# A change to a kernel

A Trainium2 kernel in raw Bass. Each change is traced through the code before it is run; then its result is given, and at the end why.

## The inputs

From the reference program:

~~~python
kernel_name = 'mk_adaln_ffn_d2_seqx_r8_19e266'
~~~

The reference program's inputs, by name, type and shape:

~~~text
x: float32 [16, 128, 128]
fside_BxSxS_0: float32 [16, 128, 128]
itok_B_18_1004: int32 [16]
itok_B_0_2: int32 [16]
L0_cond_Wq: float32 [128, 128]
L0_cond_bq: float32 [128]
L0_cond_Wk: float32 [128, 128]
L0_cond_bk: float32 [128]
L0_cond_Wv: float32 [128, 128]
L0_cond_bv: float32 [128]
L0_cond_Wo: float32 [128, 128]
L0_cond_bo: float32 [128]
L0_cond_b_prev: float32 [1, 1, 128]
L0_cond_b_self: float32 [1, 1, 128]
L0_ffn_gate_w: float32 [128, 24]
L0_ffn_gate_b: float32 [24]
L0_ffn_w1: float32 [24, 128, 512]
L0_ffn_b1: float32 [24, 512]
L0_ffn_w2: float32 [24, 512, 128]
L0_ffn_b2: float32 [24, 128]
L1_cond_W1: float32 [128, 32]
L1_cond_b1: float32 [32]
L1_cond_v: float32 [32]
L1_ffn_gate_w: float32 [8, 128]
L1_ffn_w_gate: float32 [8, 128, 176]
L1_ffn_w_up: float32 [8, 128, 176]
L1_ffn_w_down: float32 [8, 176, 128]
L1_ffn_sw_gate: float32 [128, 352]
L1_ffn_sw_up: float32 [128, 352]
L1_ffn_sw_down: float32 [352, 128]
~~~

## The kernel

This version passes the check below. Parts that the changes do not touch are left out, as marked.

~~~python
from contextlib import ExitStack
import concourse.bass as bass
from concourse import mybir
ALU = mybir.AluOpType
ACT = mybir.ActivationFunctionType
AX_X = mybir.AxisListType.X
F32 = mybir.dt.float32
BF16 = mybir.dt.bfloat16
I32 = mybir.dt.int32
U32 = mybir.dt.uint32
P = 128
B = 16
# ... lines 13 to 27 left out
EXTRA_MIN = B * 2 - E0
EXTRA_MAX = B * 2
EXTRA = EXTRA_MAX + 1
YROWS = B * P * 2 + 1
# ... lines 32 to 44 stand in the diff
YS1 = B * P * 2
A1 = 32
ROUTE_SCALE = 2.5
BLK = 4
NB = B // BLK
W = BLK * P
def attention_moe_kernel(nc, a, out, xs0_dram, ys_dram, xs1_dram, ys1_dram):
    ctx = ExitStack()
    with ctx:
        def sb(name, shape, dt=F32):
            return ctx.enter_context(nc.sbuf_tensor(name, shape, dt))
        def bank(name):
            return ctx.enter_context(nc.psum_tensor(name, [P, 512], F32))
        def sem(name):
            return ctx.enter_context(nc.semaphore(name))
        banks = [bank(f"bank{i}") for i in range(8)]
        ident = sb("ident", [P, P])
        identb = sb("identb", [P, P], BF16)
        before = sb("before", [P, P], BF16)
# ... lines 64 to 71 left out
        ints = sb("ints", [P, 2 * B], I32)
# ... lines 73 to 99 left out
        bv_col, b1_col = (rest_w[:, 3 * P + 2 * E0 + n:3 * P + 2 * E0 + n + 1] for n in range(2))
        cbias = sb("cbias", [P, 3])
        second_w = sb("second_w", [P, A1 + E1 + 2 * FS + P])
        w1c = second_w[:, 0:A1]
# ... lines 104 to 110 stand in the diff
        xfT = [sb(f"xfT{i}", [P, 2 * P]) for i in range(2)]
        kA = sb("kA", [P, P])
        qb, prod = (sb(n, [P, P]) for n in ("qb", "prod"))
        valid = poolbias
# ... lines 115 to 144 left out
        held = sb("held", [P, E0])
# ... lines 146 to 154 left out
        nti = sb("nti", [P, E0], I32)
# ... lines 156 to 165 left out
        round_words = sb("round_words", [1, EXTRA_MAX // RING], I32)
        offset_words = sb("offset_words", [1, EXTRA_MAX // 2], I32)
# ... lines 168 to 172 left out
        order_words = sb("order_words", [1, E0 // RING], I32)
# ... lines 174 to 177 left out
        rounds = sb("rounds", [P, 2], I32)
# ... lines 179 to 221 left out
        nti1 = sb("nti1", [P, NB, E1], I32)
# ... lines 223 to 227 left out
        table1 = sb("table1", [P, 2])
        most1 = sb("most1", [P, NB - 1])
        upto1 = sb("upto1", [P, NB - 1, E1])
# ... lines 231 to 251 stand in the diff
        pool_const = sem("pool_const")
        dve_const = sem("dve_const")
        cb_in_ps = sem("cb_in_ps")
# ... lines 255 to 348 left out
        gu_in_ps = sem("gu_in_ps")
        silu_done = sem("silu_done")
        hsh_ready = sem("hsh_ready")
# ... lines 352 to 370 stand in the diff
        ob_out = sem("ob_out")
        table1_ready = sem("table1_ready")
        table1_in_ps = sem("table1_in_ps")
        bounds1_ready = sem("bounds1_ready")
        psT = banks[0:2]
        psA = banks[2:4]
        psY, psZ, psX, psO = banks[4:8]
# ... lines 378 to 389 left out
        ps_chain, ps_rows = banks[4:6], banks[6:8]
        ps_gate, ps_up = (banks[0], banks[2]), (banks[1], banks[3])
# ... lines 392 to 408 left out
        def round_word(eng, n):
            return eng.value_load(round_words[0:1, bass.ds(n, 1)], min_val=0, max_val=32 ** RING - 1)
        def of_round(word, r):
            return clamped((word // 32 ** r) % 32, E0 - 1)
        def order_word(eng, n):
            return eng.value_load(order_words[0:1, n:n + 1], min_val=0, max_val=64 ** RING - 1)
# ... lines 415 to 418 left out
        def _(sp):
# ... lines 420 to 430 left out
            sp.dma_start(xs0_dram.rearrange("(e m p) d -> m p e d", p=P, m=RUNS0)[0], fill[:, :].unsqueeze(1).broadcast_to([P, E0, RW])).then_inc(firsts_filled, 16)
# ... lines 432 to 434 left out
            sp.dma_start(wgu1[:, :, :], a["wgu1"].rearrange("d (e f) -> d e f", e=E1)).then_inc(w_l1, 16)
# ... lines 436 to 443 left out
            sp.dma_start(b2_all, a["L0_ffn_b2"].unsqueeze(0).broadcast_to([P, E0, P])).then_inc(biases_in, 16)
            sp.wait_ge(pool_const, ALL_CONSTS)
            xs1_t = xs1_dram.rearrange("(g m p) d -> g p m d", p=P, m=FILL_TILES)
            for i in range(LOADS, B):
                load(i)
                keep_w2(2 * (i - 4))
                sp.dma_start(xs1_t[i - LOADS], fill[:, :].unsqueeze(1).broadcast_to([P, FILL_TILES, RW])).then_inc(filled, 16)
# ... lines 451 to 455 left out
            def load_w1(r, e):
                sp.dma_start(w1[r][:, :], w1_d[bass.ds(e, 1)].rearrange("o d f -> (o d) f")).then_inc(tile_in[r], 16)
# ... lines 458 to 464 left out
            for n in range(E0 // RING):
                if n > 0:
                    word = order_word(sp, n)
                for r in ring:
# ... lines 469 to 473 left out
                    sp.dma_start(xt[r][:, :], xs0_m[bass.ds(e * RUNS0, 1)].rearrange("o p d -> (o p) d")).then_inc(xt_in[r], 16)
# ... lines 475 to 479 left out
            nr = sp.value_load(rounds[0:1, 0:1], min_val=EXTRA_MIN // RING, max_val=EXTRA_MAX // RING)
            whole = sp.value_load(rounds[0:1, 1:2], min_val=16 * E0 // RING, max_val=16 * (E0 + EXTRA_MAX) // RING)
            with sp.Fori(0, nr) as n:
                experts = round_word(sp, n)
                offsets = [sp.value_load(offset_words[0:1, bass.ds(2 * n + h, 1)], min_val=0, max_val=2048 ** 2 - 1) for h in range(2)]
                for r in ring:
                    j = RING * n + r
                    e = of_round(experts, r)
                    row = clamped((offsets[r // 2] // 2048 ** (r % 2)) % 2048, (B - 1) * P)
                    sp.wait_ge(xT_ready, E0 - RING + 1 + j)
                    sp.dma_start(xt[r][:, :], xs0_dram[bass.ds(e * REGION0 + row, P), :]).then_inc(xt_in[r], 16)
# ... lines 491 to 508 left out
            for j in range(TILES1):
                r, n = j % RING1, j // RING1
                if j % 3 == 0:
                    word = sp.value_load(place1[0:1, j // 3:j // 3 + 1], min_val=0, max_val=256 ** 3 - 1)
                if n > 0:
                    sp.wait_ge(y1_sent[r], 16 * n)
                m = clamped((word // 256 ** (j % 3)) % 256, XS_TILES - 1)
                sp.dma_start(xt1[r][:, :], xs1_j[bass.ds(m, 1)].rearrange("o p d -> (o p) d")).then_inc(xt1_in[r], 16)
# ... lines 517 to 519 left out
            sp.wait_ge(bounds1_ready, 1)
            for k in range(NB - 1):
                bound = sp.value_load(bounds1[0:1, k:k + 1], min_val=BLK * 2, max_val=TILES1)
                for r in range(RING1):
# ... lines 524 to 530 stand in the diff
                sp.dma_start(out[BLK * k:BLK * (k + 1)].rearrange("b t d -> t b d"), yy[k][:, :, 0, :]).then_inc(ob_out, 16)
            sp.wait_ge(ob_out, 16 * NB)
        @block.gpsimd
        def _(pool):
# ... lines 535 to 543 left out
            done(g.memset(ident[:, :], 0.0))
            done(select(ident[:, :], ALU.not_equal, [[-1, P]], 0, 1, 1.0))
# ... lines 546 to 551 left out
            done(g.tensor_copy(identb[:, :], ident[:, :]))
# ... lines 553 to 562 left out
            def second_layer_constants(i):
# ... lines 564 to 570 left out
                if i == 1:
# ... lines 572 to 579 left out
                    for t in range(8):
                        done(g.memset(pow8[0:1, t:t + 1], float(8 ** t)))
# ... lines 582 to 586 left out
            def expand(b):
# ... lines 588 to 591 left out
                if b > 0:
                    pool.wait_ge(kA_ready, b + 1)
                    g.tensor_tensor(kexp[b % 2], kA[:, :].unsqueeze(1).broadcast_to([P, NG, P]),
                                    rowmask[:, :].unsqueeze(2).broadcast_to([P, NG, P]), ALU.mult).then_inc(kexp_ready, 1)
                pool.wait_ge(qb_ready, b + 1)
                g.tensor_tensor(qexp[b % 2][:, 0:NJ, :], qb[:, :].unsqueeze(1).broadcast_to([P, NJ, P]),
                                headmask[:, :].unsqueeze(2).broadcast_to([P, NJ, P]), ALU.mult).then_inc(qexp_pool, 1)
            def send_tokens(b):
# ... lines 600 to 605 left out
                for k in range(2):
                    g.indirect_dma_start(xs0_dram, bass.IndirectOffsetOnAxis(ap=slots[:, b, k:k + 1], axis=0),
# ... lines 608 to 620 left out
            def send_results(at, r):
                g.indirect_dma_start(ys_dram, bass.IndirectOffsetOnAxis(ap=at, axis=0), yb[r][:, :], None,
# ... lines 623 to 629 left out
            nr = pool.value_load(rounds[0:1, 0:1], min_val=EXTRA_MIN // RING, max_val=EXTRA_MAX // RING)
            g.tensor_copy(row_r[0][:, :], idx[:, E0:E0 + 1]).then_inc(copied, 1)
            with pool.Fori(0, nr) as n:
                for r in ring:
# ... lines 634 to 640 left out
                    g.tensor_copy(row_r[q][:, :], idx[:, bass.ds(j + E0 + 1, 1)]).then_inc(copied, 1)
            def send_rows(k):
# ... lines 643 to 645 left out
                for t in range(BLK):
                    b = BLK * k + t
                    for s in range(2):
                        g.indirect_dma_start(xs1_dram, bass.IndirectOffsetOnAxis(ap=places1[:, b, s:s + 1], axis=0),
                                             rows[s][:, b, :], None).then_inc(rows_sent, 16)
            add_residual(2)
            add_residual(3)
            for k in range(NB):
# ... lines 654 to 660 stand in the diff
        @block.tensor
        def _(pe):
            pe.wait_ge(w_att, 16 * 2)
# ... lines 664 to 675 left out
            def turned_weights(b, g):
# ... lines 677 to 680 left out
                for j in range(NJ):
                    m = pe.transpose(psT[g % 2][:, j * P:(j + 1) * P], ps[g % 2][:, j, :], ident[:, :])
# ... lines 683 to 697 left out
            for i in range(1, STEPS):
# ... lines 699 to 726 left out
                if i == EARLY + 6:
                    pe.wait_ge(order_found, 1)
                    pe.transpose(ps_order, first_e[0:E0, 0:1], ident[0:E0, 0:E0])
# ... lines 730 to 746 left out
                if m is not None:
# ... lines 748 to 751 left out
                if active(i, 4):
# ... lines 753 to 758 left out
                    pe.transpose(ps_att, att[i % 2][:, :], ident[:, :]).then_inc(att_in_ps, 1)
# ... lines 760 to 771 left out
                if active(i, 3):
                    pe.wait_ge(oT_ready, i - 2)
                    for h in range(2):
                        m = pe.transpose(ps_o[:, h * P:(h + 1) * P], oT[:, h * P:(h + 1) * P], ident[:, :])
                if m is not None:
# ... lines 777 to 781 left out
            def transpose_tile(j, r, n):
                pe.wait_ge(xt_in[r], 16 * (n + 1))
                pe.transpose(banks[5 - r % 2][:, 0:P], xt[r][:, 0:P], ident[:, :]).then_inc(xT_in_ps, 1)
            def up(j, r, n, first):
                pe.wait_ge(tile_in[r], 16 * (n + 1))
                pe.wait_ge(xT_ready, j + 1)
                for c in range(C0):
                    if not first:
                        pe.wait_ge(gelu_done, C0 * (j - 1) + (c + 1))
                    pe.matmul(banks[c][:, 0:P], w1[r][:, c * P:(c + 1) * P], xT[r % 2][:, :], start=True, stop=True).then_inc(hid_in_ps, 1)
            def down(j, r, w2):
                for c in range(C0):
                    pe.wait_ge(gelu_done, C0 * j + (c + 1))
                    m = pe.matmul(banks[6 + r % 2][:, 0:P], hT[r % 2][:, c, :], w2(c), start=(c == 0), stop=(c == C0 - 1))
                m.then_inc(t_in_ps, 1)
            def w2_ordered(j):
                e = of_order(words0[j // RING], j % RING)
                return lambda c: w2_all[:, bass.ds(e, 1), c * P:(c + 1) * P].rearrange("p o d -> p (o d)")
# ... lines 800 to 804 left out
            for j in range(E0):
                up(j, j % RING, j // RING, j == 0)
# ... lines 807 to 811 left out
                if j == TABLE_TILE:
                    pe.wait_ge(table_ready, 1)
                    pe.wait_ge(y_ready, TABLE_TILE - 1)
                    for n in range(2):
                        pe.transpose(banks[7][0:1, n * P:(n + 1) * P], table[:, n:n + 1], ident[:, :])
                    pe.matmul(banks[7][:, 2 * P:3 * P], onesb[:, :], spread[:, :], start=True, stop=True).then_inc(table_in_ps, 1)
# ... lines 818 to 823 left out
            nr = pe.value_load(rounds[0:1, 0:1], min_val=EXTRA_MIN // RING, max_val=EXTRA_MAX // RING)
            first_extra = E0 // RING
            def extra(j, r, n):
                up(E0 + j, r, n + first_extra, False)
# ... lines 828 to 841 left out
            def turn_x2(k):
# ... lines 843 to 845 left out
                for t in range(BLK):
                    m = pe.transpose(ps_chain[k % 2][:, t * P:(t + 1) * P], x2[:, BLK * k + t, :], ident[:, :])
                m.then_inc(x2T_in_ps, 1)
            def hidden(k):
                pe.wait_ge(x2T_ready, k + 1)
                pe.matmul(ps_chain[k % 2][0:A1, :], w1c, x2T[k % 2], start=True, stop=True).then_inc(th_in_ps, 1)
            def scores_along(k):
                pe.wait_ge(th_done, k + 1)
                pe.matmul(ps_chain[k % 2][:, :], vB, th[:, :], start=True, stop=True).then_inc(bend_in_ps, 1)
            def turn_weights(k):
                pe.wait_ge(pn_ready, k + 1)
                for t in range(BLK):
                    m = pe.transpose(ps_chain[k % 2][:, t * P:(t + 1) * P], pn[:, t, :], ident[:, :])
                m.then_inc(pn_in_ps, 1)
            def pooled_turned(k):
                pe.wait_ge(pnT_ready, k + 1)
                for t in range(BLK):
                    m = pe.matmul(ps_chain[k % 2][:, t * P:(t + 1) * P], x2[:, BLK * k + t, :], pnT[:, t * P:(t + 1) * P], start=True, stop=True)
# ... lines 864 to 871 left out
            def logits(k):
                pe.wait_ge(plT_ready, k + 1)
                for t in range(BLK):
                    m = pe.matmul(ps_chain[k % 2][:, t * E1:(t + 1) * E1], plT[k][:, t * P:(t + 1) * P], gate1T, start=True, stop=True)
                m.then_inc(lg1_in_ps, 1)
            def ranks(k):
                d = ps_chain[k % 2]
# ... lines 879 to 881 left out
                pe.matmul(d[:, r0 + E1:2 * r0 + E1], onesb[:, :], pickb[:, 0, :].unsqueeze(1).broadcast_to([P, BLK, E1]), start=True, stop=False)
                pe.matmul(d[:, r0 + E1:2 * r0], before[:, :], pickb[:, 1:, :].rearrange("p b e -> p (b e)"), start=False, stop=False)
                for t in range(1, BLK):
                    m = pe.matmul(d[:, r0 + (t + 1) * E1:2 * r0 + E1], onesb[:, :], pickb[:, t, :].unsqueeze(1).broadcast_to([P, BLK - t, E1]),
# ... lines 886 to 903 left out
            def turn_table():
                pe.wait_ge(table1_ready, 1)
                for n in range(2):
                    m = pe.transpose(ps_chain[0][0:1, n * P:(n + 1) * P], table1[:, n:n + 1], ident[:, :])
# ... lines 908 to 953 left out
            shared(3, 0)
            turn_table()
            shared_down(2)
# ... lines 957 to 963 stand in the diff
                return (words[j // 8] // 8 ** (j % 8)) % 8
            def turn_tile1(j):
                r = j % RING1
                pe.wait_ge(xt1_in[r], 16 * (j // RING1 + 1))
                if j >= 2:
# ... lines 969 to 1005 stand in the diff
        def _(act):
            s = nc.scalar
            act.wait_ge(pool_const, 2)
            s.activation(gelu_warm[:, :], ident[:, 0:1], ACT.Exp)
# ... lines 1010 to 1018 left out
            def keep_turned(b, g):
# ... lines 1020 to 1023 left out
                s.activation(pT[g % 2][:, :], psT[g % 2][:, :], ACT.Identity).then_inc(pT_ready, 1)
            for i in range(1, STEPS):
# ... lines 1026 to 1032 left out
                if active(i, 1):
# ... lines 1034 to 1038 left out
                    s.activation(v32[(i - 1) % 3][:, :, 0:VW], ps_v1, ACT.Identity, scale=keymask[:, i - 1:i]).then_inc(v_ready, 1)
                keep_turned(i - 3, 3)
                weights(i - 2, 1)
                if active(i, 1):
# ... lines 1043 to 1047 left out
                    s.activation(qb[:, :], ps_q, ACT.Identity, bias=cbias[:, 2:3]).then_inc(qb_ready, 1)
                keep_turned(i - 2, 0)
                if active(i, 3):
                    act.wait_ge(pv_done, 4 * (i - 2))
                    atleast(act, mid_in_ps, i - 1)
                    s.activation(oT, psO[:, 0:2 * P], ACT.Identity).then_inc(oT_ready, 1)
                if active(i, 4):
# ... lines 1055 to 1058 left out
                    s.activation(attT[i % 2][:, :], ps_att, ACT.Identity, bias=bv_col).then_inc(attT_ready, 1)
# ... lines 1060 to 1065 left out
            def gelu_tile(j, r, first):
                for c in range(C0):
# ... lines 1068 to 1070 left out
                    s.activation(hT[r % 2][:, c, :], banks[c][:, 0:P], ACT.Gelu,
# ... lines 1072 to 1075 left out
            nr = act.value_load(rounds[0:1, 0:1], min_val=EXTRA_MIN // RING, max_val=EXTRA_MAX // RING)
# ... lines 1077 to 1079 left out
            def keep_x2T(k):
# ... lines 1081 to 1083 left out
                s.activation(x2T[k % 2], ps_chain[k % 2][:, :], ACT.Identity).then_inc(x2T_ready, 1)
            def tanhs(k):
# ... lines 1086 to 1088 left out
                s.activation(th[:, :], ps_chain[k % 2][0:A1, :], ACT.Tanh, bias=b1_col[0:A1]).then_inc(th_done, 1)
# ... lines 1090 to 1096 left out
            def keep_pnT(k):
# ... lines 1098 to 1101 left out
                s.activation(pnT, ps_chain[k % 2][:, :], ACT.Identity).then_inc(pnT_ready, 1)
            def keep_plT(k):
                act.wait_ge(pl_in_ps, k + 1)
                s.activation(plT[k], ps_chain[k % 2][:, :], ACT.Identity).then_inc(plT_ready, 1)
            def keep_rows(k):
                act.wait_ge(ro_in_ps, k + 1)
                for r in rows:
                    m = s.activation(r[:, BLK * k:BLK * (k + 1), 0:P], ps_rows[k % 2][:, :].rearrange("p (b d) -> p b d", b=BLK), ACT.Identity)
# ... lines 1110 to 1115 left out
            def silus(k, c):
# ... lines 1117 to 1120 left out
                s.activation(sg[n % 2][0:m, :], ps_gate[n % 2][0:m, :], ACT.Silu).then_inc(silu_done, 1)
# ... lines 1122 to 1155 left out
            route_exps(3)
            silus(2, 1)
            silus(2, 2)
# ... lines 1159 to 1175 stand in the diff
            class Chain:
                def __init__(self, s, per):
                    self.s, self.per, self.k, self.base = s, per, 0, 0
# ... lines 1179 to 1184 left out
                def link(self, ins):
                    self.add(ins)
                    dve.wait_ge(self.s, self.base + self.k)
# ... lines 1188 to 1201 left out
            cc.link(v.tensor_reduce(rowmask[:, :], ind[:, :].rearrange("p (g j) -> p g j", g=NG), AX_X, ALU.add))
            v.tensor_scalar(rowmask[:, :], rowmask[:, :], 0.0, None, ALU.is_gt).then_inc(rows_masked, 1)
            def valid_keys(b):
                cc.add(v.tensor_tensor(valid[:, b:b + 2, :], iota_k[:, :].unsqueeze(1).broadcast_to([P, 2, P]),
                                       lens[:, b:b + 2].unsqueeze(2).broadcast_to([P, 2, P]), ALU.is_lt))
            valid_keys(0)
            cc.add(v.tensor_reduce(headmask[:, :], ind[:, :].rearrange("p (g j) -> p j g", g=NG), AX_X, ALU.add))
# ... lines 1209 to 1228 left out
            def below_maximum(b, g):
# ... lines 1230 to 1237 left out
                cm.link(v.tensor_reduce(ofg(mx), view, AX_X, ALU.max, negate=True))
                v.tensor_tensor(ofg(ntop), ofg(mx), ofg(nself[b % 2]), ALU.min).then_inc(top_ready, 1)
            def attended(i):
# ... lines 1241 to 1253 left out
                if active(i, 3):
                    cn.join()
                    atleast(dve, att_in_ps, b - 1)
                    v.tensor_tensor(hd(att[b % 2][:, :]), hd(t2[:, :]), rec[:, :].unsqueeze(2).broadcast_to([P, H, DH]), ALU.mult).then_inc(att_ready, 1)
            def pick_stages(b):
# ... lines 1259 to 1264 left out
                cl.link(v.tensor_tensor(onehot[:, b, :, :], iota_e[:, :].unsqueeze(1).broadcast_to([P, 2, E0]),
                                        topf[:, :].unsqueeze(2).broadcast_to([P, 2, E0]), ALU.is_equal))
                v.tensor_tensor(picked[b % 2][:, :], onehot[:, b, 0, :], onehot[:, b, 1, :], ALU.add).then_inc(picks_ready, 1)
            co = Chain(chain_o, 20)
            def find_order():
# ... lines 1270 to 1282 left out
                co.link(v.tensor_reduce(first_e[:, :], sel_e[:, :], AX_X, ALU.add))
                v.tensor_tensor(first_e[:, :], first_e[:, :], late_e[:, :], ALU.add).then_inc(order_found, 1)
            def pack_order():
                by_round = lambda t: t.rearrange("p (n r) -> p n r", r=RING)
                co.link(v.tensor_tensor(by_round(packed_e[:, :]), by_round(ps_order), pow64[:, :].unsqueeze(1).broadcast_to([1, E0 // RING, RING]), ALU.mult))
                co.link(v.tensor_reduce(wordf_e[:, :], by_round(packed_e[:, :]), AX_X, ALU.add))
                v.tensor_copy(order_words[:, :], wordf_e[:, :]).then_inc(order_ready, 1)
            for i in range(1, STEPS):
# ... lines 1291 to 1298 left out
                if active(i, 3):
                    b = i - 3
                    dve.wait_ge(ws_ready, b + 1)
                    v.tensor_tensor(hd(t1[:, :]), hd(ps_vs[b % 2]), ws[b % 2][:, :].unsqueeze(2).broadcast_to([P, H, DH]), ALU.mult).then_inc(t1_ready, 1)
# ... lines 1303 to 1323 left out
                if active(i, 5):
                    v.tensor_tensor(rows_all[:, :, i - 5, 0:P], ps_a[:, 0:P].unsqueeze(1).broadcast_to([P, 2, P]),
                                    biasB[:, 0:P].unsqueeze(1).broadcast_to([P, 2, P]), ALU.add).then_inc(a_ready, 1)
# ... lines 1327 to 1332 left out
                if i == 1:
                    dve.wait_ge(rows_masked, 1)
                    dve.wait_ge(kA_ready, 1)
                    v.tensor_tensor(kexp[0], kA[:, :].unsqueeze(1).broadcast_to([P, NG, P]),
                                    rowmask[:, :].unsqueeze(2).broadcast_to([P, NG, P]), ALU.mult).then_inc(kexp_ready, 1)
                below_maximum(i - 2, 2)
                if active(i, 6):
                    cr.join()
                    cr.link(v.tensor_tensor(rsel[:, :, :], onehot[:, i - 6, :, :], rank[:, :].unsqueeze(1).broadcast_to([P, 2, E0]), ALU.mult))
                    v.tensor_reduce(slotf[:, i - 6, :], rsel[:, :, :], AX_X, ALU.add).then_inc(slots_ready, 1)
# ... lines 1343 to 1395 left out
            def take_xT(j, r, n, known):
# ... lines 1397 to 1407 left out
                v.tensor_copy(xT[r % 2][:, :], banks[5 - r % 2][:, 0:P]).then_inc(xT_ready, 1)
            def take_y(j, r, n, b2):
                dve.wait_ge(t_in_ps, j + 1)
                atleast(dve, y_out[r], 16 * n)
                v.tensor_tensor(yb[r][:, :], banks[6 + r % 2][:, 0:P], b2, ALU.add).then_inc(y_ready, 1)
# ... lines 1413 to 1441 left out
            along = lambda t, k: t[:, BLK * k:BLK * (k + 1)].unsqueeze(2).broadcast_to([P, BLK, P])
# ... lines 1443 to 1473 left out
            nr = dve.value_load(rounds[0:1, 0:1], min_val=EXTRA_MIN // RING, max_val=EXTRA_MAX // RING)
# ... lines 1475 to 1477 left out
            def keep_weights(word, r):
                e = of_round(word, r)
                v.tensor_copy(w2_r[r], w2_all[:, bass.ds(e, 1), :].rearrange("p o f -> p (o f)")).then_inc(weights_kept, 1)
                v.tensor_copy(b2_r[r], b2_all[:, bass.ds(e, 1), :].rearrange("p o d -> p (o d)")).then_inc(weights_kept, 1)
# ... lines 1482 to 1486 left out
            word = dve.value_load(round_words[0:1, 0:1], min_val=0, max_val=32 ** RING - 1)
# ... lines 1488 to 1518 left out
            def bend(k):
# ... lines 1520 to 1523 left out
                cx.link(v.tensor_tensor(ms[:, :, :], ps_chain[k % 2][:, :].rearrange("p (b l) -> p b l", b=BLK), poolbias[:, blk, :], ALU.add))
                v.tensor_reduce(nm[:, :], ms[:, :, :], AX_X, ALU.max, negate=True).then_inc(bend_ready, 1)
            def weigh(k):
# ... lines 1527 to 1532 left out
                v.tensor_tensor(pn[:, :, :], pe_[:, :, :], rs_[:, :].unsqueeze(2).broadcast_to([P, BLK, P]), ALU.mult).then_inc(pn_ready, 1)
            def choose(k):
# ... lines 1535 to 1538 left out
                cx.link(v.tensor_copy(l8[:, :, :].rearrange("p b e -> p (b e)"), ps_chain[k % 2][:, 0:BLK * E1]))
# ... lines 1540 to 1548 left out
                for n in range(2):
                    cx.add(v.tensor_tensor(oh1[:, :, n, :], iota_e[:, 0:E1].unsqueeze(1).broadcast_to([P, BLK, E1]),
# ... lines 1551 to 1553 left out
            def find_places(k):
                r0, d = BLK * E1, ps_chain[k % 2]
                dve.wait_ge(rank1_in_ps, k + 1)
                cx.link(v.tensor_tensor(rank1[:, :, :], d[:, r0:2 * r0].rearrange("p (b e) -> p b e", b=BLK),
                                        held1[:, k, :].unsqueeze(1).broadcast_to([P, BLK, E1]), ALU.add))
# ... lines 1559 to 1562 left out
                cx.link(v.tensor_reduce(placef1[:, :], rsel1[:, :, :, :].rearrange("p b k e -> p (b k) e"), AX_X, ALU.add))
                v.tensor_copy(places1[:, BLK * k:BLK * (k + 1), :].rearrange("p b k -> p (b k)"), placef1[:, :]).then_inc(places_ready, 1)
            def route_gates(k):
                dve.wait_ge(e_done, k + 1)
                blk = slice(BLK * k, BLK * (k + 1))
                cx.add(v.tensor_reduce(z8[:, :], e10[:, :, 0:E1], AX_X, ALU.add))
# ... lines 1569 to 1587 left out
            def order_tiles(part):
                levels, tiles = iota_k[:, 1:LEVELS1 + 1], ntf1[:, NB - 1, :]
                if part == 0:
                    cx.link(v.scalar_tensor_tensor(out=nti1[:, :, :], in0=held1[:, 1:, :], scalar=float(P - 1),
                                                   in1=region1[:, :].unsqueeze(1).broadcast_to([P, NB, E1]), op0=ALU.add, op1=ALU.subtract))
                    cx.link(v.tensor_scalar(nti1[:, :, :], nti1[:, :, :], 7, None, ALU.arith_shift_right))
                    cx.link(v.tensor_copy(ntf1[:, :, :], nti1[:, :, :]))
                    cx.link(v.tensor_tensor(under_level[:, :, :], levels.unsqueeze(2).broadcast_to([P, LEVELS1, E1]),
                                            tiles.unsqueeze(1).broadcast_to([P, LEVELS1, E1]), ALU.min))
                    cx.link(v.tensor_reduce(at_level[:, :], under_level[:, :, :], AX_X, ALU.add))
                    cx.add(v.tensor_scalar(past1[:, :], at_level[:, :], iota_p[:, 0:1], None, ALU.is_le))
                    cx.add(v.scalar_tensor_tensor(out=under1[:, :], in0=at_level[:, :], scalar=iota_p[:, 0:1], in1=at_level[:, :], op0=ALU.is_le, op1=ALU.mult))
                if part == 1:
                    cx.join()
                    cx.add(v.tensor_reduce(lev1[:, :], past1[:, :], AX_X, ALU.add))
                    cx.link(v.tensor_reduce(base1[:, :], under1[:, :], AX_X, ALU.max))
                    cx.add(v.scalar_tensor_tensor(out=turn1[:, :], in0=iota_p[:, 0:1], scalar=1.0, in1=base1[:, :], op0=ALU.add, op1=ALU.subtract))
                    cx.link(v.tensor_scalar(alive1[:, :], tiles, lev1[:, 0:1], None, ALU.is_gt))
                    cx.link(v.tensor_tensor_scan(prefix1[:, :], ones_e[:, 0:E1], alive1[:, :], 0.0, ALU.mult, ALU.add))
                    cx.link(v.scalar_tensor_tensor(out=sel1[:, :], in0=prefix1[:, :], scalar=turn1[:, 0:1], in1=alive1[:, :], op0=ALU.is_equal, op1=ALU.mult))
                    cx.link(v.tensor_tensor(sel1[:, :], sel1[:, :], iota_e[:, 0:E1], ALU.mult))
                    cx.link(v.tensor_reduce(table1[:, 0:1], sel1[:, :], AX_X, ALU.add))
# ... lines 1610 to 1623 stand in the diff
                cx.link(v.tensor_reduce(most1[:, :], ntf1[:, 0:NB - 1, :], AX_X, ALU.max))
                cx.link(v.tensor_tensor(upto1[:, :, :], ntf1[:, NB - 1, :].unsqueeze(1).broadcast_to([P, NB - 1, E1]),
                                        most1[:, :].unsqueeze(2).broadcast_to([P, NB - 1, E1]), ALU.min))
                cx.link(v.tensor_reduce(bound1[:, :], upto1[:, :, :], AX_X, ALU.add))
                v.tensor_copy(bounds1[:, :], bound1[:, :]).then_inc(bounds1_ready, 1)
# ... lines 1629 to 1637 stand in the diff
            bend(1)
            choose(0)
            weigh(1)
            find_places(0)
# ... lines 1642 to 1669 left out
            shared(3, 0)
            plan1()
            shared_sum(2)
# ... lines 1673 to 1702 stand in the diff
            for k in range(NB):
                blk = slice(BLK * k, BLK * (k + 1))
                dve.wait_ge(yy_in[k], 16)
# ... lines 1706 to 1708 left out
_INS = ['x', 'xfT', 'first_w', 'ints', 'rest_w', 'second_w', 'wgu1', 'wsd', 'wdb1', 'L0_cond_Wo', 'L0_ffn_w1', 'L0_ffn_w2', 'L0_ffn_b2', 'L1_ffn_w_down']
def kernel(**inputs):
    import numpy as _np
# ... lines 1712 to 1716 left out
    laid = {name: _np.asarray(v) for name, v in inputs.items()}
    f32 = _np.float32
    col = lambda name: laid[name].reshape(-1, 1)
    every = lambda name: _np.broadcast_to(laid[name].reshape(1, -1), (P, laid[name].size))
    grouped = lambda w: w.reshape(-1, NG, 2, 2, DH).transpose(0, 2, 1, 3, 4).reshape(-1, P)
    laid["xfT"] = _np.concatenate([laid["x"].transpose(0, 2, 1), laid["fside_BxSxS_0"].transpose(0, 2, 1)], axis=2)
    laid["ints"] = _np.concatenate([every("itok_B_18_1004"), every("itok_B_0_2")], axis=1)
    wo = grouped(laid["L0_cond_Wo"].T).T
    laid["first_w"] = _np.concatenate([laid["L0_cond_Wq"], laid["L0_cond_Wk"], grouped(laid["L0_cond_Wv"]), col("L0_cond_b_prev"),
                                       col("L0_cond_b_self"), col("L0_cond_bk"), col("L0_cond_bq")], axis=1)
    below = lambda rows, w: _np.concatenate([w, _np.zeros((rows - w.shape[0], w.shape[1]), f32)], axis=0)
    laid["rest_w"] = _np.concatenate([wo.T, _np.broadcast_to(col("L0_cond_bo"), (P, P)), laid["L0_ffn_gate_w"], every("L0_cond_bo"),
# ... lines 1729 to 1735 stand in the diff
    b1 = laid["L0_ffn_b1"].reshape(E0, C0, P).transpose(0, 2, 1)
    laid["L0_ffn_w1"] = _np.concatenate([laid["L0_ffn_w1"], b1], axis=2)
    laid["L0_ffn_w2"] = laid["L0_ffn_w2"].reshape(E0, C0, P, P).transpose(0, 2, 1, 3).reshape(E0, P, F0)
    for name in _INS:
        v = _np.ascontiguousarray(laid[name])
# ... lines 1741 to 1750 left out
~~~

## The check

Each version is built for the chip and then run in the instruction-level simulator with its race detector on. The run must end, and the outputs must be finite and agree with the reference within bounds. A version can fail by a data race, a semaphore race, a deadlock, NaN or inf, wrong values, a read of memory that it has not written, or a refusal by the build. The simulator fills memory that was never written with NaN and refuses most reads of bytes that still belong to an earlier tile. The race detector takes semaphore waits and drains, with what follows from them, as order. Queue order serves between TensorE's matmuls and transposes, except in the row-tile case below; on another engine it does not order a compute instruction's write after an earlier compute instruction's read, whatever the distance. It also counts as data races, when nothing orders them, two engines on one PSUM bank and 32-partition quadrant, reads included; two matmuls from different row tiles of one tiling mode into one bank and quadrant; and two Pool instructions in which different Q7 cores both read or both write the same 16 partitions, the cores being counted from each operand's start partition. A wait on an engine's compute instruction covers its earlier compute instructions. Most reads of SBUF or PSUM bytes last written under another tensor's name are refused, padding included.

## Change 1, to the kernel above

~~~diff
--- before.py
+++ after.py
@@ -32,13 +32,16 @@
 E1, F1 = 8, 176
 FS = 2 * F1
 FR = F1 - P
+UP1 = 3 * P
+GAP1 = 64
 NSH = [(0, 128), (128, 128), (256, 96)]
 NS1 = len(NSH)
 RW = P + 2
-TILES1 = B * P * 2 // P + E1
+TILES1 = B * P * 2 // P + E1 - 1
+TABLE1 = TILES1 + 1
 RING1 = 8
 LEVELS1 = 2 * B // 2
-WORDS1 = (TILES1 + 2) // 3
+WORDS1 = (TABLE1 + 2) // 3
 FILL_TILES = 14
 FILLS = 10
 XS_TILES = FILLS * FILL_TILES
@@ -104,7 +107,7 @@
         gate1T = second_w[:, A1:A1 + E1]
         wsg, wsu = (second_w[:, A1 + E1 + n * FS:A1 + E1 + (n + 1) * FS] for n in range(2))
         vB = second_w[0:A1, A1 + E1 + 2 * FS:]
-        wgu1 = sb("wgu1", [P, E1, 2 * F1])
+        wgu1 = sb("wgu1", [P, E1, UP1])
         wda1 = sb("wda1", [P, E1, P])
         wdb1 = sb("wdb1", [P, E1, P])
         wsd = sb("wsd", [P, len(NSH), P])
@@ -231,21 +234,21 @@
         bound1 = sb("bound1", [P, NB - 1])
         bounds1 = sb("bounds1", [P, NB - 1], I32)
         spare = aux[:, B * P:(B + E0) * P]
-        words1 = sb("words1", [1, TILES1 // 8], I32)
+        words1 = sb("words1", [1, TABLE1 // 8], I32)
         place1 = sb("place1", [1, WORDS1], I32)
         pow8 = sb("pow8", [1, 8])
         pow256 = sb("pow256", [1, 3])
         scaled1 = sb("scaled1", [1, 3 * WORDS1])
         wordp1 = sb("wordp1", [1, WORDS1])
-        wordf1 = sb("wordf1", [1, TILES1 // 8])
+        wordf1 = sb("wordf1", [1, TABLE1 // 8])
         sg = [part(9 + i) for i in range(2)]
         hsh = [part(11 + c) for c in range(NS1)]
         xt1 = [late[:, 16 * W + RW * r:16 * W + RW * (r + 1)] for r in range(RING1)]
         yb1 = [late[:, 16 * W + RW * RING1 + P * r:16 * W + RW * RING1 + P * (r + 1)] for r in range(RING1)]
         xT1 = [part(22)[:, P * i:P * (i + 1)] for i in range(2)]
-        ht1 = [spare[:, 1024 + 256 * i:1280 + 256 * i] for i in range(2)]
+        wgu1_r = [spare[:, UP1 * i:UP1 * (i + 1)] for i in range(2)]
         hT1 = [spare[:, 1536 + 256 * i:1792 + 256 * i] for i in range(2)]
-        sg1 = [spare[:, 2048 + 256 * i:2048 + 256 * i + F1] for i in range(2)]
+        sg1 = [spare[:, 2048 + 256 * i:2304 + 256 * i] for i in range(2)]
         w_att = sem("w_att")
         w_rest = sem("w_rest")
         w_l1 = sem("w_l1")
@@ -352,19 +355,19 @@
         out_acc = sem("out_acc")
         shared_in = sem("shared_in")
         filled = sem("filled")
-        ht1_zero = sem("ht1_zero")
+        hT1_zero = sem("hT1_zero")
         rows_sent = sem("rows_sent")
         plan1_ready = sem("plan1_ready")
         xt1_in = [sem(f"xt1_in{r}") for r in range(RING1)]
         xT1_in_ps = sem("xT1_in_ps")
         xT1_ready = sem("xT1_ready")
+        rest1_in_ps = sem("rest1_in_ps")
         gu1_in_ps = sem("gu1_in_ps")
         silu1_done = sem("silu1_done")
-        ht1_ready = sem("ht1_ready")
-        hT1_in_ps = sem("hT1_in_ps")
         hT1_ready = sem("hT1_ready")
         y1_in_ps = sem("y1_in_ps")
-        yb1_ready = sem("yb1_ready")
+        yb1_ready = [sem(f"yb1_ready{i}") for i in range(2)]
+        w1_kept = sem("w1_kept")
         y1_sent = [sem(f"y1_sent{r}") for r in range(RING1)]
         yy_in = [sem(f"yy_in{k}") for k in range(NB)]
         ob_ready = sem("ob_ready")
@@ -524,7 +527,7 @@
                     sp.wait_ge(y1_sent[r], (bound + (RING1 - 1 - r)) // RING1 * 16)
                 load_results(k)
             for r in range(RING1):
-                sp.wait_ge(y1_sent[r], 16 * (TILES1 // RING1))
+                sp.wait_ge(y1_sent[r], 16 * ((TILES1 + RING1 - 1 - r) // RING1))
             load_results(NB - 1)
             for k in range(NB):
                 sp.wait_ge(ob_ready, k + 1)
@@ -654,7 +657,7 @@
                 send_rows(k)
             for j in range(TILES1):
                 r = j % RING1
-                pool.wait_ge(yb1_ready, j + 1)
+                pool.wait_ge(yb1_ready[j % 2], j // 2 + 1)
                 pool.wait_ge(xt1_in[r], 16 * (j // RING1 + 1))
                 g.indirect_dma_start(ys1_dram, bass.IndirectOffsetOnAxis(ap=xt1[r][:, P:P + 1].bitcast(U32), axis=0),
                                      yb1[r][:, :], None, bounds_check=YS1, oob_is_err=False).then_inc(y1_sent[r], 16)
@@ -957,7 +960,7 @@
             shared(3, 1)
             shared(3, 2)
             shared_down(3)
-            words = [None] * (TILES1 // 8)
+            words = [None] * (TABLE1 // 8)
             def expert(j):
                 if words[j // 8] is None:
                     words[j // 8] = pe.value_load(words1[0:1, j // 8:j // 8 + 1], min_val=0, max_val=8 ** 8 - 1)
@@ -969,37 +972,31 @@
                     pe.wait_ge(xT1_ready, j - 1)
                 pe.transpose(banks[j % 2][:, 0:P], xt1[r][:, 0:P], ident[:, :]).then_inc(xT1_in_ps, 1)
             def up1(j):
-                e = expert(j)
+                w = wgu1_r[j % 2]
+                pe.wait_ge(w1_kept, j + 1)
                 pe.wait_ge(xT1_ready, j + 1)
                 if j >= 2:
-                    pe.wait_ge(ht1_ready, j - 1)
-                pe.matmul(banks[2 + j % 2][:, 0:2 * F1], xT1[j % 2][:, :], wgu1[:, bass.ds(e, 1), :].rearrange("p o f -> p (o f)"),
-                          start=True, stop=True).then_inc(gu1_in_ps, 1)
-            def turn_hidden1(j):
-                pe.wait_ge(ht1_ready, j + 1)
-                if j >= 2:
                     pe.wait_ge(hT1_ready, j - 1)
-                for c in range(2):
-                    m = pe.transpose(banks[4 + j % 2][:, c * P:(c + 1) * P], ht1[j % 2][:, c * P:(c + 1) * P], ident[:, :])
-                m.then_inc(hT1_in_ps, 1)
+                pe.matmul(banks[4 + j % 2][:, 0:P], w[:, 2 * P:3 * P], xT1[j % 2][:, :], start=True, stop=True).then_inc(rest1_in_ps, 1)
+                pe.matmul(banks[2 + j % 2][:, 0:P], w[:, 0:P], xT1[j % 2][:, :], start=True, stop=True)
+                pe.matmul(banks[2 + j % 2][:, P:2 * P], w[:, P:2 * P], xT1[j % 2][:, :], start=True, stop=True).then_inc(gu1_in_ps, 1)
             def down1(j):
                 e = expert(j)
                 pe.wait_ge(hT1_ready, j + 1)
                 if j >= 2:
-                    pe.wait_ge(yb1_ready, j - 1)
+                    pe.wait_ge(yb1_ready[j % 2], j // 2)
                 y = banks[6 + j % 2][:, 0:P]
                 pe.matmul(y, hT1[j % 2][:, 0:P], wda1[:, bass.ds(e, 1), :].rearrange("p o d -> p (o d)"), start=True, stop=False)
                 pe.matmul(y, hT1[j % 2][:, P:2 * P], wdb1[:, bass.ds(e, 1), :].rearrange("p o d -> p (o d)"), start=False, stop=True).then_inc(y1_in_ps, 1)
             pe.wait_ge(plan1_ready, 1)
             pe.wait_ge(shared_in, NB)
             turn_tile1(0)
+            turn_tile1(1)
             for j in range(TILES1 + 2):
                 if j < TILES1:
                     up1(j)
-                if j + 1 < TILES1:
-                    turn_tile1(j + 1)
-                if 0 <= j - 1 < TILES1:
-                    turn_hidden1(j - 1)
+                if j + 2 < TILES1:
+                    turn_tile1(j + 2)
                 if j >= 2:
                     down1(j - 2)
         @block.scalar
@@ -1159,17 +1156,36 @@
             silus(3, 0)
             silus(3, 1)
             silus(3, 2)
-            for j in range(TILES1 + 1):
-                if j < TILES1:
-                    act.wait_ge(gu1_in_ps, j + 1)
-                    if j >= 2:
-                        act.wait_ge(ht1_ready, j - 1)
-                    s.activation(sg1[j % 2][:, :], banks[2 + j % 2][:, 0:F1], ACT.Silu).then_inc(silu1_done, 1)
-                if j >= 1:
-                    act.wait_ge(hT1_in_ps, j)
-                    if j >= 3:
-                        act.wait_ge(y1_in_ps, j - 2)
-                    s.activation(hT1[(j - 1) % 2][:, :], banks[4 + (j - 1) % 2][:, 0:2 * P], ACT.Identity).then_inc(hT1_ready, 1)
+            def keep_xT1(j):
+                act.wait_ge(xT1_in_ps, j + 1)
+                if j >= 2:
+                    act.wait_ge(gu1_in_ps, j - 1)
+                s.activation(xT1[j % 2][:, :], banks[j % 2][:, 0:P], ACT.Identity).then_inc(xT1_ready, 1)
+            def silus1(j):
+                if j >= 2:
+                    act.wait_ge(hT1_ready, j - 1)
+                act.wait_ge(rest1_in_ps, j + 1)
+                s.activation(sg1[j % 2][0:FR, P:2 * P], banks[4 + j % 2][GAP1:GAP1 + FR, 0:P], ACT.Silu).then_inc(silu1_done, 1)
+                act.wait_ge(gu1_in_ps, j + 1)
+                s.activation(sg1[j % 2][:, 0:P], banks[2 + j % 2][:, 0:P], ACT.Silu).then_inc(silu1_done, 1)
+            def result1(j):
+                r = j % RING1
+                act.wait_ge(y1_in_ps, j + 1)
+                if j >= RING1:
+                    act.wait_ge(y1_sent[r], 16 * (j // RING1))
+                act.wait_ge(xt1_in[r], 16 * (j // RING1 + 1))
+                s.activation(yb1[r][:, :], banks[6 + j % 2][:, 0:P], ACT.Identity, scale=xt1[r][:, P + 1:P + 2]).then_inc(yb1_ready[j % 2], 1)
+            keep_xT1(0)
+            keep_xT1(1)
+            for j in range(TILES1):
+                silus1(j)
+                if j + 2 < TILES1:
+                    keep_xT1(j + 2)
+                if j >= 2 and j % 2 == 0:
+                    result1(j - 2)
+            for j in range(TILES1 - 2, TILES1):
+                if j % 2 == 0:
+                    result1(j)
         @block.vector
         def _(dve):
             v = nc.vector
@@ -1610,14 +1626,14 @@
                     v.scalar_tensor_tensor(out=table1[:, 1:2], in0=table1[:, 0:1], scalar=float(RUNS), in1=lev1[:, :], op0=ALU.mult, op1=ALU.add).then_inc(table1_ready, 1)
             def plan1():
                 dve.wait_ge(table1_in_ps, 1)
-                experts, places = ps_chain[0][0:1, 0:TILES1], ps_chain[0][0:1, P:P + 3 * WORDS1]
+                experts, places = ps_chain[0][0:1, 0:TABLE1], ps_chain[0][0:1, P:P + 3 * WORDS1]
                 cx.link(v.tensor_tensor(scaled1[:, :].rearrange("p (w t) -> p w t", t=3), places.rearrange("p (w t) -> p w t", t=3),
                                         pow256[:, :].unsqueeze(1).broadcast_to([1, WORDS1, 3]), ALU.mult))
                 cx.link(v.tensor_reduce(wordp1[:, :], scaled1[:, :].rearrange("p (w t) -> p w t", t=3), AX_X, ALU.add))
                 cx.add(v.tensor_copy(place1[:, :], wordp1[:, :]))
-                cx.link(v.tensor_tensor(scaled1[:, 0:TILES1].rearrange("p (w t) -> p w t", t=8), experts.rearrange("p (w t) -> p w t", t=8),
-                                        pow8[:, :].unsqueeze(1).broadcast_to([1, TILES1 // 8, 8]), ALU.mult))
-                cx.link(v.tensor_reduce(wordf1[:, :], scaled1[:, 0:TILES1].rearrange("p (w t) -> p w t", t=8), AX_X, ALU.add))
+                cx.link(v.tensor_tensor(scaled1[:, 0:TABLE1].rearrange("p (w t) -> p w t", t=8), experts.rearrange("p (w t) -> p w t", t=8),
+                                        pow8[:, :].unsqueeze(1).broadcast_to([1, TABLE1 // 8, 8]), ALU.mult))
+                cx.link(v.tensor_reduce(wordf1[:, :], scaled1[:, 0:TABLE1].rearrange("p (w t) -> p w t", t=8), AX_X, ALU.add))
                 cx.link(v.tensor_copy(words1[:, :], wordf1[:, :]))
                 v.engine_nop().then_inc(plan1_ready, 1)
             def bound_blocks():
@@ -1629,9 +1645,9 @@
             mixing(0)
             cb.join()
             bend(0)
-            for t in ht1:
-                v.memset(t[:, F1:2 * P], 0.0).then_inc(ht1_zero, 1)
-            dve.wait_ge(ht1_zero, 2)
+            for t in hT1:
+                v.memset(t[:, P:2 * P], 0.0).then_inc(hT1_zero, 1)
+            dve.wait_ge(hT1_zero, 2)
             mixing(1)
             weigh(0)
             mixing(2)
@@ -1673,30 +1689,36 @@
             shared(3, 1)
             shared(3, 2)
             shared_sum(3)
-            def turned1(j):
-                dve.wait_ge(xT1_in_ps, j + 1)
+            def hidden1(j):
+                dve.wait_ge(silu1_done, 2 * j + 1)
                 if j >= 2:
-                    dve.wait_ge(gu1_in_ps, j - 1)
-                v.tensor_copy(xT1[j % 2][:, :], banks[j % 2][:, 0:P]).then_inc(xT1_ready, 1)
-            def hidden1(j):
-                dve.wait_ge(silu1_done, j + 1)
-                if j >= 2:
-                    dve.wait_ge(hT1_in_ps, j - 1)
-                v.tensor_tensor(ht1[j % 2][:, 0:F1], sg1[j % 2][:, :], banks[2 + j % 2][:, F1:2 * F1], ALU.mult).then_inc(ht1_ready, 1)
+                    dve.wait_ge(y1_in_ps, j - 1)
+                v.tensor_tensor(hT1[j % 2][0:FR, P:2 * P], sg1[j % 2][0:FR, P:2 * P], banks[4 + j % 2][0:FR, 0:P], ALU.mult)
+                dve.wait_ge(silu1_done, 2 * j + 2)
+                v.tensor_tensor(hT1[j % 2][:, 0:P], sg1[j % 2][:, 0:P], banks[2 + j % 2][:, P:2 * P], ALU.mult).then_inc(hT1_ready, 1)
             def result1(j):
                 r = j % RING1
                 dve.wait_ge(y1_in_ps, j + 1)
                 if j >= RING1:
                     dve.wait_ge(y1_sent[r], 16 * (j // RING1))
                 dve.wait_ge(xt1_in[r], 16 * (j // RING1 + 1))
-                v.tensor_scalar(yb1[r][:, :], banks[6 + j % 2][:, 0:P], xt1[r][:, P + 1:P + 2], None, ALU.mult).then_inc(yb1_ready, 1)
-            turned1(0)
+                v.tensor_scalar(yb1[r][:, :], banks[6 + j % 2][:, 0:P], xt1[r][:, P + 1:P + 2], None, ALU.mult).then_inc(yb1_ready[j % 2], 1)
+            words = [None] * (TABLE1 // 8)
+            def keep_weights1(j):
+                if words[j // 8] is None:
+                    words[j // 8] = dve.value_load(words1[0:1, j // 8:j // 8 + 1], min_val=0, max_val=8 ** 8 - 1)
+                e = (words[j // 8] // 8 ** (j % 8)) % 8
+                if j >= 2:
+                    dve.wait_ge(gu1_in_ps, j - 1)
+                v.tensor_copy(wgu1_r[j % 2], wgu1[:, bass.ds(e, 1), :].rearrange("p o f -> p (o f)")).then_inc(w1_kept, 1)
+            keep_weights1(0)
+            keep_weights1(1)
             for j in range(TILES1 + 2):
-                if j + 1 < TILES1:
-                    turned1(j + 1)
                 if j < TILES1:
                     hidden1(j)
-                if j >= 2:
+                if j + 2 < TILES1:
+                    keep_weights1(j + 2)
+                if j >= 2 and j % 2 == 1:
                     result1(j - 2)
                 if j == RING1:
                     bound_blocks()
@@ -1729,7 +1751,10 @@
                                       every("L0_ffn_gate_b"), grouped(laid["L0_cond_bv"].reshape(1, P)).T, below(P, col("L1_cond_b1"))], axis=1)
     laid["second_w"] = _np.concatenate([laid["L1_cond_W1"], laid["L1_ffn_gate_w"].T, laid["L1_ffn_sw_gate"], laid["L1_ffn_sw_up"],
                                         below(P, _np.broadcast_to(col("L1_cond_v"), (A1, P)))], axis=1)
-    laid["wgu1"] = _np.concatenate([laid["L1_ffn_w_gate"], laid["L1_ffn_w_up"]], axis=2).transpose(1, 0, 2).reshape(P, E1 * 2 * F1)
+    gate, up = laid["L1_ffn_w_gate"], laid["L1_ffn_w_up"]
+    room = _np.zeros((E1, P, GAP1 - FR), f32)
+    laid["wgu1"] = _np.concatenate([gate[:, :, 0:P], up[:, :, 0:P], up[:, :, P:F1], room, gate[:, :, P:F1], room],
+                                   axis=2).transpose(1, 0, 2).reshape(P, E1 * UP1)
     laid["wsd"] = below(NS1 * P, laid["L1_ffn_sw_down"]).reshape(NS1, P, P).transpose(1, 0, 2).reshape(P, NS1 * P)
     laid["L0_cond_Wo"] = wo
     laid["wdb1"] = below(P, laid["L1_ffn_w_down"][:, P:F1].transpose(1, 0, 2).reshape(F1 - P, E1 * P))
~~~

### Trace

1. Hunks in order.
 - Constants: UP1=384, GAP1=64, TILES1 40→39, TABLE1=40, WORDS1 stays (42)//3=14.
 - `wgu1` goes from [P,8,352] to [P,8,384].
 - `words1` and `wordf1` are sized by TABLE1. `wgu1_r` takes spare 0:768, `hT1` keeps 1536:2048, `sg1` takes 2048:2560, and `ht1` goes.
 - Semaphores: `rest1_in_ps` and `w1_kept` are new, `yb1_ready` becomes two, and two are removed.
 - SP: the final `y1_sent` counts. Pool: the `yb1_ready` index.
 - PE: `up1` makes three transposed matmuls into banks 4/5 and 2/3. `turn_hidden1` goes, and tiles are turned two ahead.
 - ACT: `keep_xT1`, `silus1`, even `result1`. DVE: `hidden1`, `keep_weights1`, odd `result1`, memset of `hT1`.
 - Host: the `wgu1` layout.

2. Do 39 tiles suffice? There are 4096 rows over 8 experts, each rounded up to 128. The sum is at most (4096+8·127)/128 = 39.9, hence 39. `bounds1` has `max_val=TILES1`=39 and its true values obey that. The table still packs 40 entries into 5 words of 8, so TABLE1//8=5 is exact.

3. Final SP counts are (39+7-r)//8: r=0 gives 5, r=6 gives 5 (tiles 6, 14, 22, 30, 38), and r=7 gives 39//8=4 (7, 15, 23, 31). All match what Pool issues.

4. Weight layout. The host concatenates 128 gate, 128 up, 48 up rest, 16 zero, 48 gate rest and 16 zero, making 384=UP1. Output partition m of the rest matmul is column 256+m, so the up rest sits at 0:48 and the gate rest at 64:112. ACT reads `[GAP1:GAP1+FR]`=64:112 and DVE reads 0:48. The operands of `matmul(out, w, xT1)` give [hidden, token], which is the lhsT that `down1` needs. The values agree with gate·up.

5. Operand legality. The ACT read starts at partition 64 and its output at 0, both quadrant starts, 48 partitions each. DVE `tensor_tensor` takes one SBUF and one PSUM input, both at partition 0. Matmul outputs are 128 columns inside one bank. Two `start=True` matmuls share bank 2+j%2 at columns 0:128 and 128:256. The Trainium skill's PSUM page says `first_mm` clears bits and not data, and neither group accumulates further, so both results stand.

6. Is there unwritten memory in `hT1[:, P:2P]`? Rows 48:128 come from the memset, awaited by `hT1_zero` ≥ 2, and rows 0:48 from `hidden1`. The later `hT1_ready` from DVE carries both to PE. `sg1[:, P:2P]` is read only on 0:FR, which ACT writes.

7. Space in `spare`: its end is E0·128 columns. The old `sg1` ended at 2304+176=2480, requiring E0≥20, and 20·128=2560 is exactly the new end, so it fits. The views 0:768, 1536:2048 and 2048:2560 are disjoint. Other views of `aux` lie in left-out lines. The old memset at 1024:1536 was issued at the same point. SBUF growth from `wgu1` is 1024 bytes per partition; the total cannot be formed.

8. Does DVE read `wgu1` before its DMA lands? The DMA increments `w_l1`, and `keep_weights1` has no such wait. The old PE read `wgu1` in `up1` with no `w_l1` wait between `shared(3, 0)` and its loop, so PE's wait lies earlier. DVE runs `shared_sum(3)` first, which consumes PE's `shared_down(3)`, issued after that wait. The order follows transitively. `words1` is written by DVE itself under `cx.link`.

9. First trips on banks. PE waits `plan1_ready` and `shared_in` ≥ NB, then transposes into banks 0 and 1. Shared step 3,1 is n=10 (banks 0, 1) and step 3,2 is n=11 (banks 2, 3). DVE reads both before `shared_sum(3)`. Bank 4 was last read by `plan1`, bank 5 earlier in the chain. ACT's gate reads precede DVE's through `silu_done`. The increment of `shared_in` itself is not printed.

10. ACT now writes `xT1` and even `yb1`. Its first such write follows `xT1_in_ps`, which PE raises after the waits of step 9, so earlier DVE and PE users are ordered.

11. Steady trip j=10.
 - PE `up1(10)` waits `w1_kept`≥11, `xT1_ready`≥11 and `hT1_ready`≥9, i.e. `hidden1(8)` done with banks 4 and 2. `hidden1(8)` itself waited `silu1_done`≥18, so ACT's reads of those banks are done.
 - `silus1(10)` waits `hT1_ready`≥9 before overwriting `sg1[0]`.
 - `keep_xT1(12)` waits `gu1_in_ps`≥11, so `up1(10)` has read `xT1[0]`.
 - `keep_weights1(12)` waits the same before overwriting `wgu1_r[0]`. The rest matmul is earlier on PE than the one counted.
 - `hidden1(10)` waits `y1_in_ps`≥9, so `down1(8)` has read `hT1[0]`.

12. Do ACT and DVE collide in bank 4+j%2? DVE starts after `silu1_done`≥2j+1, whose increment belongs to the completed ACT read; the quadrants also differ (2-3 against 0-1). In bank 2+j%2 DVE waits 2j+2. The first DVE multiply has no increment, but `hT1_ready` on the second covers it.

13. Results. Even j go to ACT on bank 6, odd j to DVE on bank 7; `yb1[r]` has the parity of j. `down1(10)` waits `yb1_ready[0]`≥5, which is `result1(8)`. Pool at j=38 waits `yb1_ready[0]`≥20; ACT makes 0..36 in the loop (19) and 38 in the tail, 20 in all. DVE makes 1..37, 19, and Pool's last odd wait is 19. Each semaphore has one incrementing engine, so no increment can stand in for another's.

14. Deadlock? `up1(j)` needs `keep_weights1(j)` and `keep_xT1(j)` from consumer iteration j-2. These need `up1(j-2)` and `turn_tile1(j)`, both in PE iteration j-2. `result1(j-2)` needs `down1(j-2)` in PE iteration j, which needs `hidden1(j-2)` and `result1(j-4)`, both earlier. PE turns tile j+2 once `y1_sent` of tile j-6 has freed its slot, and that result is already past. Last trips j=39, 40 leave PE only `down1(37)` and `down1(38)`; both match. No cycle appears.

15. Slot reuse: `xt1[r]` is reloaded after `y1_sent[r]`. Pool issues that send only after `yb1_ready`, i.e. after ACT or DVE has read the scale column, and PE's transpose precedes.

16. Forecast: every count and buffer turn closes. The riskiest new access is DVE's read of `wgu1`, closed by `shared_sum(3)` standing before `keep_weights1(0)`. Residual risk lies in the SBUF total and in unseen views of `aux`. A pass is expected.

Verdict before the run: it passes the check (chance of passing: 83 in 100).

### Result

The version passed the check. It also gave the right result on a Trainium2 chip.

## Why change 1 passed

A near version was refused by the build:

~~~text
AssertionError: a register-held lhsT / LDWEIGHTS address is not supported with float32 operands
  line 1747, in kernel: attention_moe_kernel(nc, aps, out, xs0, ys, xs1, ys1)
  line 662, in attention_moe_kernel: @block.tensor
  line 995, in _: up1(j)
  line 978, in up1: pe.matmul(banks[4 + j % 2][:, 0:P], w[:, 2 * P:3 * P], xT1[j % 2][:, :], start=True, stop=True).then_inc(rest1_in_ps, 1)
~~~

From that version to this one (the hunks that bear on the fault; 4 others are left out):

~~~diff
--- before.py
+++ after.py
@@ -247,4 +247,5 @@
         yb1 = [late[:, 16 * W + RW * RING1 + P * r:16 * W + RW * RING1 + P * (r + 1)] for r in range(RING1)]
         xT1 = [part(22)[:, P * i:P * (i + 1)] for i in range(2)]
+        wgu1_r = [spare[:, UP1 * i:UP1 * (i + 1)] for i in range(2)]
         hT1 = [spare[:, 1536 + 256 * i:1792 + 256 * i] for i in range(2)]
         sg1 = [spare[:, 2048 + 256 * i:2304 + 256 * i] for i in range(2)]
@@ -366,5 +367,6 @@
         hT1_ready = sem("hT1_ready")
         y1_in_ps = sem("y1_in_ps")
-        yb1_ready = sem("yb1_ready")
+        yb1_ready = [sem(f"yb1_ready{i}") for i in range(2)]
+        w1_kept = sem("w1_kept")
         y1_sent = [sem(f"y1_sent{r}") for r in range(RING1)]
         yy_in = [sem(f"yy_in{k}") for k in range(NB)]
@@ -971,6 +973,6 @@
                 pe.transpose(banks[j % 2][:, 0:P], xt1[r][:, 0:P], ident[:, :]).then_inc(xT1_in_ps, 1)
             def up1(j):
-                e = expert(j)
-                w = wgu1[:, bass.ds(e, 1), :].rearrange("p o f -> p (o f)")
+                w = wgu1_r[j % 2]
+                pe.wait_ge(w1_kept, j + 1)
                 pe.wait_ge(xT1_ready, j + 1)
                 if j >= 2:
@@ -1689,9 +1703,21 @@
                     dve.wait_ge(y1_sent[r], 16 * (j // RING1))
                 dve.wait_ge(xt1_in[r], 16 * (j // RING1 + 1))
-                v.tensor_scalar(yb1[r][:, :], banks[6 + j % 2][:, 0:P], xt1[r][:, P + 1:P + 2], None, ALU.mult).then_inc(yb1_ready, 1)
+                v.tensor_scalar(yb1[r][:, :], banks[6 + j % 2][:, 0:P], xt1[r][:, P + 1:P + 2], None, ALU.mult).then_inc(yb1_ready[j % 2], 1)
+            words = [None] * (TABLE1 // 8)
+            def keep_weights1(j):
+                if words[j // 8] is None:
+                    words[j // 8] = dve.value_load(words1[0:1, j // 8:j // 8 + 1], min_val=0, max_val=8 ** 8 - 1)
+                e = (words[j // 8] // 8 ** (j % 8)) % 8
+                if j >= 2:
+                    dve.wait_ge(gu1_in_ps, j - 1)
+                v.tensor_copy(wgu1_r[j % 2], wgu1[:, bass.ds(e, 1), :].rearrange("p o f -> p (o f)")).then_inc(w1_kept, 1)
+            keep_weights1(0)
+            keep_weights1(1)
             for j in range(TILES1 + 2):
                 if j < TILES1:
                     hidden1(j)
-                if j >= 2:
+                if j + 2 < TILES1:
+                    keep_weights1(j + 2)
+                if j >= 2 and j % 2 == 1:
                     result1(j - 2)
                 if j == RING1:
~~~

It could most easily have broken at the stationary operand of `up1`. The old matmul kept `xT1` as lhsT and took `wgu1[:, bass.ds(e, 1), :]` as rhs. The new one swaps them to get [hidden, token] directly, so the expert's weights become lhsT.

The near version kept `w = wgu1[:, bass.ds(e, 1), :].rearrange(...)`, an address held in a register, on float32 data. The build refused it at the first matmul of `up1`: "a register-held lhsT / LDWEIGHTS address is not supported with float32 operands". The rule comes from the message.

Here `keep_weights1` does the indexed read on DVE, and PE reads `w = wgu1_r[j % 2]`, an address fixed at build time. `down1` still indexes `wda1` and `wdb1` by register, but as rhs, with static `hT1` as lhsT.

The copy is ordered both ways. `pe.wait_ge(w1_kept, j + 1)` precedes the matmuls. `dve.wait_ge(gu1_in_ps, j - 1)` holds copy j until `up1(j-2)` has read that buffer. Even results move to ACT, and `yb1_ready` is split by parity, so each semaphore has one incrementing engine.

The trace in hindsight. The outcome was reached without the fact that decides it. Step 5 checked partitions and banks but not whether the lhsT address is static; step 4 noted only that `w` is an operand. Steps 11 and 13 do close the new buffer turns and the split semaphore: 20 even and 19 odd increments, recounted.

Step 7 is false in "The old memset at 1024:1536": it wrote `t[:, F1:2 * P]`, columns 1200:1280 and 1456:1536 of `spare`; the new one writes 1664:1792 and 1920:2048.

Steps 8 and 9 rested on left-out lines: PE's `w_l1` wait, the body of `shared_sum`, the numbering of `shared` and the increment of `shared_in`. The pass settles those doubts, the SBUF total and the views of `aux` for this version.

To carry over. When a change swaps matmul operands, check whether the new lhsT is float32 at a register-held address; if it is copied to a fixed buffer first, check the wait before the read and the wait before the buffer is overwritten.
